# A change to a kernel

A Trainium2 kernel in Tile. Each change is traced through the code before it is run; then its result is given, and at the end why.

## The inputs

The reference program's inputs, by name, type and shape:

~~~text
x: float32 [8, 56, 56, 192]
L0_conv_p_w: float32 [576, 192]
L0_conv_p_b: float32 [576]
L0_conv_q_w: float32 [576, 192]
L0_conv_q_b: float32 [576]
L0_conv_v_w: float32 [576, 192]
L0_conv_v_b: float32 [576]
L0_conv_o_w: float32 [192, 576]
L0_conv_o_b: float32 [192]
L0_conv_slope: float32 [1, 576]
L0_conv_t1_w0: float32 [32, 1]
L0_conv_t1_b0: float32 [32]
L0_conv_t1_ws: float32 [3, 32, 32]
L0_conv_t1_bs: float32 [3, 32]
L0_conv_t1_wo: float32 [576, 32]
L0_conv_t1_bo: float32 [576]
L0_conv_t2_w0: float32 [32, 1]
L0_conv_t2_b0: float32 [32]
L0_conv_t2_ws: float32 [3, 32, 32]
L0_conv_t2_bs: float32 [3, 32]
L0_conv_t2_wo: float32 [576, 32]
L0_conv_t2_bo: float32 [576]
L1_conv_p_w: float32 [576, 192]
L1_conv_p_b: float32 [576]
L1_conv_q_w: float32 [576, 192]
L1_conv_q_b: float32 [576]
L1_conv_v_w: float32 [576, 192]
L1_conv_v_b: float32 [576]
L1_conv_o_w: float32 [192, 576]
L1_conv_o_b: float32 [192]
L1_conv_slope: float32 [1, 576]
L1_conv_t1_w0: float32 [32, 1]
L1_conv_t1_b0: float32 [32]
L1_conv_t1_ws: float32 [3, 32, 32]
L1_conv_t1_bs: float32 [3, 32]
L1_conv_t1_wo: float32 [576, 32]
L1_conv_t1_bo: float32 [576]
L1_conv_t2_w0: float32 [32, 1]
L1_conv_t2_b0: float32 [32]
L1_conv_t2_ws: float32 [3, 32, 32]
L1_conv_t2_bs: float32 [3, 32]
L1_conv_t2_wo: float32 [576, 32]
L1_conv_t2_bo: float32 [576]
L2_conv_dw_kernel: float32 [7, 7, 1, 192]
L2_conv_dw_bias: float32 [192]
L2_conv_ln_gamma: float32 [192]
L2_conv_ln_beta: float32 [192]
L2_conv_w0: float32 [192, 768]
L2_conv_b0: float32 [768]
L2_conv_w1: float32 [768, 192]
L2_conv_b1: float32 [192]
L2_conv_gamma: float32 [192]
L3_conv_Wq: float32 [192, 192]
L3_conv_Wk: float32 [192, 192]
L3_conv_Wv: float32 [192, 192]
L3_conv_Wfc: float32 [192, 192]
L3_conv_bfc: float32 [192]
L3_conv_pos_embedding: float32 [13, 13]
~~~

## The kernel

This version passes the check below. Parts that the changes do not touch are left out, as marked.

~~~python
import math
from contextlib import ExitStack
import numpy as np
import concourse.bacc as bacc
import concourse.bass as bass
import concourse.tile as tile
from concourse import mybir
from concourse.bass_utils import run_bass_kernel_spmd
from concourse.masks import make_identity
F32 = mybir.dt.float32
AF = mybir.ActivationFunctionType
ALU = mybir.AluOpType
AX = mybir.AxisListType
PSUM = bass.MemoryType.PSUM
DRAM = bass.MemoryType.DRAM
ENGINES = {mybir.EngineType.PE, mybir.EngineType.Activation, mybir.EngineType.DVE}
B, H, W, C = 8, 56, 56, 192
T = H * W
HALF = [slice(0, 64), slice(64, 128)]
TT = 448
NT = T // TT
D1 = 576
DC = 64
GN_EPS = 1e-5
def view(ap, offset, dims):
    return bass.AP(ap.tensor, ap.offset + offset, [ap.ap[0], *dims])
class Net:
    def __init__(self, ctx, tc, dram, inputs):
        self.tc, self.nc, self.dram, self.inp = tc, tc.nc, dram, inputs
        nc = self.nc
        self.const = ctx.enter_context(tc.tile_pool(name="const", bufs=1))
        self.ident = self.const.tile([128, 128], F32, name="ident")
        make_identity(nc, self.ident)
        self.pmat = self.const.tile([128, 6, 128], F32, name="pmat")
        nc.sync.dma_start(self.pmat, inputs["pmat"])
        self.gneps = self.const.tile([128, 1], F32, name="gneps")
        nc.gpsimd.memset(self.gneps, GN_EPS)
        ps = ctx.enter_context(tc.tile_pool(name="ps", bufs=4, space=PSUM))
        self.bank2 = lambda: ps.tile([128, 2, 512], F32, name="bank2")
        self.norms = []
    def pair_gn_tile(self, name):
        return self.const.tile([128, B // 2, 3, 2], F32, name=name)
    def pair_gn_finish(self, st, gn, j):
        nc, pool = self.nc, self.const
        mv = pool.tile([128, 3, 2], F32, name="gn_mv", bufs=2)
# ... lines 46 to 60 left out
        mean = pool.tile([128, 3], F32, name="gn_mean", bufs=2)
        nc.vector.tensor_copy(mean, grouped(mv[:, :, 0]))
        dev = pool.tile([128, 3], F32, name="gn_dev", bufs=2)
# ... lines 64 to 67 left out
        std = pool.tile([128, 3], F32, name="gn_std", bufs=2)
        nc.scalar.activation(std, grouped(dev), AF.Sqrt, bias=self.gneps)
        nc.vector.reciprocal(gn[:, j, :, 0], std)
        nc.vector.scalar_tensor_tensor(
            gn[:, j, :, 1], mean, -1.0, gn[:, j, :, 0], ALU.mult, ALU.mult
        )
    def norm_part(self):
        while self.norms:
            try:
                next(self.norms[0])
                return
            except StopIteration:
                self.norms.pop(0)
    def all_norms(self):
        while self.norms:
            self.norm_part()
            if self.norms:
                yield -1.0
    def load_pair(self, to, xs, j, tok):
        self.nc.sync.dma_start(to, xs[j, :, :, tok].rearrange("k p t -> p k t"))
    def store_pair(self, xs, j, tok, of):
        self.nc.gpsimd.dma_start(xs[j, :, :, tok].rearrange("k p t -> p k t"), of)
    def store_samples(self, xs, j, tok, of):
        for s in range(2):
            self.nc.gpsimd.dma_start(xs[j + 4 * s, 0:128, tok], of[:, s, :])
            self.nc.gpsimd.dma_start(xs[j + 4 * s, 128:C, tok], of[HALF[s], 2, :])
    def decay_tables(self, L, p, tables):
        nc, inp = self.nc, self.inp
        tv = p.tile([32, 111], F32, name="tv", bufs=1)
        nc.sync.dma_start(tv, inp["tvec"])
        pows = []
        for c in range(5):
            m = min(128, D1 - 128 * c)
            sl = p.tile([128, 1], F32, name="sl")
# ... lines 102 to 104 left out
            pw = p.tile([128, 64], F32, name="pw", bufs=5)
            nc.gpsimd.memset(pw[:m, 0:1], 1.0)
            n = 1
            while n < 64:
# ... lines 109 to 112 left out
                if n < 64:
                    sq = p.tile([128, 1], F32, name="sl")
# ... lines 115 to 117 left out
        for d in range(2):
            t = f"{L}_t{d + 1}"
            w0 = p.tile([32, 2], F32, name="w0")
            nc.sync.dma_start(w0[:, 0:1], inp[f"{t}_w0"])
            nc.sync.dma_start(w0[:, 1:2], inp[f"{t}_b0"])
            ws = p.tile([32, 3, 32], F32, name="ws")
            nc.sync.dma_start(ws, inp[f"{t}_ws"])
            bs = p.tile([32, 3], F32, name="bs")
            nc.sync.dma_start(bs, inp[f"{t}_bs"])
            wo = p.tile([32, D1], F32, name="wo")
            nc.sync.dma_start(wo, inp[f"{t}_wo"])
            bo = p.tile([128, 5], F32, name="bo")
            nc.sync.dma_start(bo, inp[f"{t}_bo"])
            h = p.tile([32, 111], F32, name="h")
            nc.vector.tensor_scalar(h, tv, w0[:, 0:1], w0[:, 1:2], ALU.mult, ALU.add)
            nc.vector.tensor_scalar(h, h, 0.0, None, ALU.max)
            for i in range(3):
                hp = self.bank2()[:32, 0, :111]
                nc.tensor.matmul(hp, ws[:, i, :], h, start=True, stop=True)
                h = p.tile([32, 111], F32, name="h")
                nc.vector.tensor_scalar(h, hp, bs[:, i : i + 1], 0.0, ALU.add, ALU.max)
            for c in range(5):
                m = min(128, D1 - 128 * c)
                ap = self.bank2()[:, 0, :111]
                nc.tensor.matmul(
                    ap[:m], wo[:, 128 * c : 128 * c + m], h, start=True, stop=True
                )
                a = p.tile([128, 112], F32, name="a")
# ... lines 146 to 157 left out
    def input_stats(self, xs, gn, j0, p):
        nc = self.nc
        for j in (j0, j0 + 1):
            st = self.tp.tile([128, 3, 14, 6], F32, name="st", bufs=2)
            for t in range(NT):
                x = p.tile([128, 3, TT], F32, name="x", bufs=7)
                self.load_pair(x, xs, j, slice(t * TT, (t + 1) * TT))
                for k in range(3):
                    nc.vector.bn_stats(st[:, k, t, :], x[:, k, :])
            self.norms.append(self.pair_gn_finish(st[:, :, :NT], gn, j))
            for more in self.all_norms():
                pass
    def tno_qv(self, L, j0, xs, gn, qv):
        nc, p, inp = self.nc, self.tp, self.inp
        GT = 256
        if j0 == 0:
            self.wq = self.wqp.tile([128, 3, 2 * D1], F32, name="wq", bufs=1)
# ... lines 175 to 177 left out
        def load(g):
            t0, n = g * GT, min(GT, T - g * GT)
            x = p.tile([128, 2, 3, GT], F32, name="t6")
            of = xs[j0 : j0 + 2, :, :, t0 : t0 + n].rearrange("j k p t -> p (j k) t")
            nc.sync.dma_start(x[:, :, :, :n].rearrange("p j k t -> p (j k) t"), of)
            return x, t0, n
        def normalize(x, t0, n):
            for j in range(2):
                for k in range(3):
                    nc.scalar.activation(
                        x[:, j, k, :n],
                        x[:, j, k, :n],
                        AF.Identity,
                        bias=gn[:, j0 + j, k, 1:2],
                        scale=gn[:, j0 + j, k, 0:1],
                    )
        def unit(x, s, m, c0, n, z):
# ... lines 195 to 213 left out
        def multiply(m, n, z, at, c0):
# ... lines 215 to 218 left out
            prod = p.tile([128, 4, DC * 4], F32, name="t4")
# ... lines 220 to 222 left out
            stores[:] = [
                lambda: nc.sync.dma_start(
                    qv[2 * n0 : 2 * n0 + 2 * k, at : at + m, :].rearrange("n t e -> t n e"),
                    prod[:m, :k].rearrange("p n (h e) -> p (n h) e", h=2),
# ... lines 227 to 233 left out
        yield from self.all_norms()
        normalize(*loaded[0])
        late = None
        for g in range(groups):
            x, t0, n = loaded.pop(0)
            for s in range(0, n, 128):
                m = min(128, n - s)
                for c0 in range(0, 2 * D1, 512):
                    k = min(512, 2 * D1 - c0)
                    if late is not None:
                        multiply(*late)
                    if c0 == 1024 and s + 128 >= n and g + 1 < groups:
                        normalize(*loaded[0])
                    z = p.tile([128, 512, 4], F32, name="t8")
                    unit(x, s, m, c0, k, z)
# ... lines 249 to 252 left out
        multiply(*late)
        stores[0]()
    def tno_toeplitz(self, j0, tables, qv, o):
        nc, p = self.nc, self.tz
        PR = H // 2
        def load(n):
            blk, d = divmod(n, 2)
            q = p.tile([128, H, 128], F32, name="q", bufs=2)
            if d == 0:
                for half, eng in ((0, nc.sync), (1, nc.scalar)):
                    of = qv[2 * blk + half, :T].rearrange("(h w) e -> w h e", w=W)
                    eng.dma_start(q[64 * half : 64 * half + W], of)
            else:
                of = qv[2 * blk : 2 * blk + 2].rearrange("n (h w) e -> (n h) (w e)", w=W)
                nc.scalar.dma_start(q.rearrange("p i e -> p (i e)"), of)
            return q
        def matrices(n):
            blk, d = divmod(n, 2)
            tab = tables[d]
            for half in range(2):
                at = tab.offset + (blk * DC + 32 * half) * 112
                src = bass.AP(tab.tensor, at, [[1, H], [112, 32], [1, H]])
                to = self.tms[n % 2][64 * half : 64 * half + H, : 32 * H]
                nc.scalar.dma_start(to.rearrange("p (c w) -> p c w", w=H), src)
        def along(n, q, ot, g):
            tm = self.tms[n % 2]
            pt = self.bank2()
            for j in range(4):
                c = 4 * g + j
                for s in range(2):
                    for r in range(2):
                        rows = slice(64 * r, 64 * r + 56)
                        nc.tensor.matmul(
                            pt[64 * s : 64 * s + 64, r, j * 112 : (j + 1) * 112],
                            tm[rows, c * H : c * H + 64],
                            q[rows, PR * s : PR * s + PR, 4 * c : 4 * c + 4],
                            start=True,
                            stop=True,
                        )
            nc.scalar.copy(
                view(ot, 4 * g, [[112 * 32, 2], [32, 112], [1, 4]]),
                view(pt, 0, [[512, 2], [1, 112], [112, 4]]),
            )
        def turned(d, ot, s, r, i0, n):
            pz = self.bank2().rearrange("p k (i q) -> p (k i) q", q=128)
            for i in range(n):
                at = (r * PR + i0 + i) * 128
                nc.tensor.transpose(pz[:, i, :120], ot[:120, at : at + 128], self.ident[:120, :120])
            if d == 0:
                to = view(s, r * T + i0 * W + 55, [[W, n], [PR * W, 2], [-1, W]])
                nc.vector.tensor_copy(to, view(pz, 0, [[128, n], [64, 2], [1, 56]]))
            else:
                to = view(s, r * T + 55 * W + i0, [[-W, H], [PR, 2], [1, n]])
                nc.vector.tensor_add(to, to, view(pz, 0, [[1, 56], [64, 2], [128, n]]))
        def store(blk, s, half):
            for b in range(4):
                part, row = divmod(blk * DC + 32 * half, 128)
                if part < 4:
                    part += b // 2 * 4
                else:
                    part, row = 8, row + b // 2 * 64
                to = o[j0 + b % 2, part, row : row + 32, :]
                nc.gpsimd.dma_start(to, s[32 * b : 32 * b + 32, half, :])
        NS = 2 * (D1 // DC)
        loaded = []
        for n in range(2):
            loaded.append(load(n))
            matrices(n)
        yield 8.0
        late = []
        for n in range(NS):
            blk, d = divmod(n, 2)
            q = loaded.pop(0)
            ot = p.tile([128, 2 * PR * 128], F32, name="ot", bufs=1)
            if d == 0:
                s = p.tile([128, 2, T], F32, name="s", bufs=1)
            for g in range(8):
                along(n, q, ot, g)
                if g % 4 == 3:
                    if g == 7 and n + 2 < NS:
                        loaded.append(load(n + 2))
                        matrices(n + 2)
                    yield 3.2
                    for f in late:
                        store(*f)
                    late = []
            for u in range(8):
                turned(d, ot, s, u // 4, u % 4 * 7, 7)
                if u % 4 == 3:
                    yield 3.2
                    for f in late:
                        store(*f)
                    late = [(blk, s, u // 4)] if d == 1 else []
        for f in late:
            store(*f)
    def tno_out(self, L, j0, xs, gn, o, ys, gn_next):
        nc, p, inp = self.nc, self.tp, self.inp
        N = 224
        if j0 == 0:
            self.wo = p.tile([128, 2 * D1 + 5 * C + 7], F32, name="wo", bufs=1)
        wo = self.wo
        pw = wo[:, : 2 * D1].rearrange("p (k c) -> p k c", k=2)
        ow = wo[:, 2 * D1 : 2 * D1 + 5 * C].rearrange("p (k c) -> p k c", k=5)
        pb, ob = wo[:, 2 * D1 + 5 * C : -2], wo[:, -2:]
        for to, name in ((pw, "pw"), (ow, "ow"), (pb, "pb"), (ob, "ob")) if j0 == 0 else ():
            nc.sync.dma_start(to, inp[f"{L}_{name}"])
        def load_x(j, t):
            x = p.tile([128, 3, 2 * N], F32, name="t6")
            self.load_pair(x, xs, j, slice(t * N, (t + 2) * N))
            return x
        def load_s(j, t):
            s = p.tile([128, 9, N], F32, name="t8")
            nc.sync.dma_start(s, o[j, :, :, t * N : (t + 1) * N].rearrange("k p t -> p k t"))
            return s
        def normalize(j, x):
            xn = p.tile([128, 3, N], F32, name="t4")
            for k in range(3):
                nc.vector.tensor_scalar(
                    xn[:, k, :], x[:, k, :], gn[:, j, k, 0:1], gn[:, j, k, 1:2], ALU.mult, ALU.add
                )
            return xn
        def step(now, before, after):
            if now:
                xn, s = now[5], now[3]
                gs = [self.bank2() for i in range(2)]
            if before:
                g = before[3]
            P = self.bank2()
            po2, rem = P[:, 0, 256 : 256 + N], P[:, 1, 256 : 256 + N]
            mm = nc.tensor.matmul
            if now:
                for c in range(4):
                    for b in range(2):
                        mm(
                            gs[c // 2][:, b, c % 2 * 256 : c % 2 * 256 + N],
                            pw[:, 0, 128 * c : 128 * c + 128],
                            xn[:, b],
                            start=c % 2 == 0,
                            stop=False,
                        )
            if before:
                for c in range(4):
                    for b in range(2):
                        mm(P[:, b, :N], ow[:, c, 0:128], g[:, 4 * b + c], start=c == 0, stop=False)
            if now:
                for c in range(4):
                    for b in range(2):
                        mm(
                            gs[c // 2][:, b, c % 2 * 256 : c % 2 * 256 + N],
                            pw[HALF[b], 1, 128 * c : 128 * c + 128],
                            xn[HALF[b], 2],
                            start=False,
                            stop=c % 2 == 1,
                        )
            if before:
                for b in range(2):
                    mm(P[:, b, :N], ow[HALF[b], 4, 0:128], g[HALF[b], 8], start=False, stop=b == 1 and not now)
            if now:
                for b in range(2):
                    mm(rem[HALF[b]], pw[:, 0, 512:D1], xn[:, b], start=not before, stop=False)
            if before:
                for c in range(4):
                    for b in range(2):
                        mm(po2[HALF[b]], ow[:, c, 128:C], g[:, 4 * b + c], start=False, stop=False)
            for b in range(2):
                if now:
                    mm(rem[HALF[b]], pw[HALF[b], 1, 512:D1], xn[HALF[b], 2], start=False, stop=True)
                if before:
                    e = 1 - b
                    mm(po2[HALF[e]], ow[HALF[e], 4, 128:C], g[HALF[e], 8], start=False, stop=True)
            if now:
                for i in range(2):
                    pg = p.tile([128, 2, 2, N], F32, name="t4")
                    for c in range(2):
                        nc.scalar.activation(
                            pg[:, c],
                            view(gs[i], c * 256, [[512, 2], [1, N]]),
                            AF.Silu,
                            bias=pb[:, 2 * i + c : 2 * i + c + 1],
                        )
                    gates.append(pg)
            if before:
                j, t, x, g, st, _ = before
                y = g[:, 0:3]
                nc.vector.scalar_tensor_tensor(
                    y[:, 0:2], P[:, :, :N], ob[:, 0:1], x[:, 0:2], ALU.add, ALU.add
                )
                nc.vector.scalar_tensor_tensor(y[:, 2], po2, ob[:, 1:2], x[:, 2], ALU.add, ALU.add)
                self.store_pair(ys, j, slice(t * N, (t + 1) * N), y)
            if now:
                pg = p.tile([128, N], F32, name="t1", bufs=1)
                nc.scalar.activation(pg, rem, AF.Silu, bias=pb[:, 4:5])
                gates.append(pg)
            return normalize(*after) if after else None
        gates = []
        def gate(s):
            for i in range(2):
                to = view(s, 2 * i * N, [[N, 2], [4 * N, 2], [1, N]])
                nc.vector.tensor_mul(to, to, gates[i])
            nc.vector.tensor_mul(s[:, 8], s[:, 8], gates[2])
            gates.clear()
        def numbers(j, t, y, st):
            for k in range(3):
                nc.vector.bn_stats(st[:, k, t, :], y[:, k, :])
            if t == T // N - 1:
                self.norms.append(self.pair_gn_finish(st, gn_next, j))
        tiles = [(j, t) for j in (j0, j0 + 1) for t in range(T // N)]
        before = None
        x2 = load_x(*tiles[0])
        s = load_s(*tiles[0])
        yield 0.0
        xn = normalize(j0, x2[:, :, :N])
        done = None
        for n, (j, t) in enumerate(tiles):
            self.norm_part()
            if before:
                gate(before[3])
            if done:
                numbers(*done)
            if t == 0:
                st = p.tile([128, 3, T // N, 6], F32, name="st", bufs=2)
            x = x2[:, :, t % 2 * N : t % 2 * N + N]
            now = (j, t, x, s, st, xn)
            after = None
            if n + 1 < len(tiles):
                if t % 2 == 0 and n + 2 < len(tiles):
                    x2_next = load_x(*tiles[n + 2])
                s = load_s(*tiles[n + 1])
                if t % 2:
                    x2 = x2_next
                at = (t + 1) % 2 * N
                after = tiles[n + 1][0], x2[:, :, at : at + N]
            xn = step(now, before, after)
            if before:
                done = *before[:2], before[3][:, 0:3], before[4]
            before = now
            yield 10.7
        gate(before[3])
        numbers(*done)
        step(None, before, None)
        numbers(*before[:2], before[3][:, 0:3], before[4])
    @staticmethod
    def weave(lane, steps=None, after=None, given=0.0, lo=0.04, hi=0.92, begin=0.9):
        total, done, gave = sum(t for _, t in lane), 0.0, 0.0
        following = [gen for gen, _ in lane[1:]] + [after]
        for (gen, t), then in zip(lane, following):
            end = done + begin * t
            for dt in gen:
                if dt is None:
                    continue
                if dt < 0:
                    gave += next(steps, 0.0) if steps is not None else 0.0
                done += max(dt, 0.0)
                if done > end and then is not None:
                    if then is after:
                        for more in steps or ():
                            pass
                    if next(then) is not None:
                        then = None
                want = (done / total - lo) / (hi - lo) * given
                while steps is not None and gave < want:
                    more = next(steps, None)
                    if more is None:
                        break
                    gave += max(more, 0.0)
        for more in steps or ():
            pass
    @staticmethod
    def part(gen, t):
        for dt in gen:
            yield dt
            t -= dt
            if t <= 0:
                return
    def tno_layers(self, x0, x1, x2, gn, last):
        tc, nc = self.tc, self.nc
        LS = ("L0", "L1")
        tables = [
            [self.dram.tile([D1, 112], F32, name=f"{L}_tab{d}") for d in range(2)] for L in LS
        ]
        qvs = {
            j0: self.dram.tile([D1 // 32, 64 * W, 128], F32, name=f"qv{j0}") for j0 in (0, 2)
        }
        o = [self.dram.tile([B // 2, 9, 128, T], F32, name=f"{L}_sum") for L in LS]
        x = (x0, x1, x2)
        with ExitStack() as ctx, ExitStack() as wqp:
            self.wqp = wqp.enter_context(tc.tile_pool(name="wqp", bufs=1, side="right"))
            self.tp = ctx.enter_context(tc.tile_pool(name="tp", bufs=3))
            Q = lambda i, j0: self.tno_qv(LS[i], j0, x[i], gn[i], qvs[j0])
            O = lambda i, j0: self.tno_out(LS[i], j0, x[i], gn[i], o[i], x[i + 1], gn[i + 1])
            TZ = lambda i, j0: self.tno_toeplitz(j0, tables[i], qvs[j0], o[i])
            QT, OT, TZT = 25 * 2.25 * 5.3, 28 * 10.7, 8 + 72 * 3.2
            with tc.tile_pool(name="tab", bufs=2) as tab:
                self.input_stats(x0, gn[0], 0, tab)
                self.decay_tables("L0", tab, tables[0])
                first = Q(0, 0)
                for n in range(20):
                    next(first)
                self.input_stats(x0, gn[0], 2, tab)
                none = tab.tile([112, 512], F32, name="none", bufs=1)
                nc.gpsimd.memset(none, 0.0)
                for qv in qvs.values():
                    to = qv[:, T:].rearrange("n (p k) e -> p n (k e)", p=112)
                    nc.gpsimd.dma_start(to, view(none, 0, [[0, D1 // 32], [1, 512]]))
                self.decay_tables("L1", tab, tables[1])
                lanes = [[(first, QT)], [(Q(0, 2), QT)], [(O(0, 0), OT), (Q(1, 0), QT)]]
                lanes += [[(O(0, 2), OT), (Q(1, 2), QT)], [(O(1, 0), OT)], [(O(1, 2), OT)]]
                self.weave(lanes[0], after=lanes[1][0][0])
            in_order = tc.manual_schedule(engines=ENGINES)
            with tc.tile_pool(name="tz", bufs=1) as self.tz, in_order:
                self.tms = []
                for i in range(2):
                    tm = self.tz.tile([120, 32 * H + 8], F32, name=f"tm{i}")
                    nc.gpsimd.memset(tm, 0.0)
                    self.tms.append(tm)
                for n, tz in enumerate((TZ(0, 0), TZ(0, 2), TZ(1, 0), TZ(1, 2))):
                    self.weave(lanes[n + 1], tz, lanes[n + 2][0][0], TZT)
                    if n == 2:
                        wqp.close()
            rest = last()
            with tc.manual_schedule(engines=ENGINES):
                self.weave(lanes[5], **rest)
    HB = 32
    def conv_pool(self, p):
        self.cv = p
        self.xts = []
        for i in range(2):
            xt = p.tile([113, H // 2 + 1, DC, 4], F32, name=f"xt{i}", bufs=1)
            self.nc.gpsimd.memset(xt[96:113], 1.0)
            self.nc.gpsimd.memset(xt[:112, 0], 0.0)
            self.xts.append(xt)
    def conv(self, L, j0, xs, gn, yd):
        nc, p, inp = self.nc, self.cv, self.inp
        PR = H // 2
        PO = PR + 1
        def load(part, t):
            x = p.tile([128, 4, TT], F32, name="x", bufs=2)
            tok = slice(t * TT, (t + 1) * TT)
            if part:
                nc.sync.dma_start(x[:, 0:2], xs[j0 : j0 + 2, 2, :, tok].rearrange("j p t -> p j t"))
            else:
                for j in range(2):
                    of = xs[j0 + j, 0:2, :, tok].rearrange("s p t -> p s t")
                    nc.sync.dma_start(x[:, 2 * j : 2 * j + 2], of)
            return x
        def matrices(i):
            cm = p.tile([128, 4, 4, 112], F32, name="cm", bufs=3)
            nc.sync.dma_start(cm.rearrange("p c k w -> p (c k w)"), inp[f"{L}_cm"][i])
            return cm
        def tokens(part, t, x):
            n = 1 if part else 2
            for i in range(2 * n):
                j, k = (i, 2) if part else (i // 2, i % 2)
                nc.scalar.activation(
                    x[:, i, :],
                    x[:, i, :],
                    AF.Identity,
                    bias=gn[:, j0 + j, k, 1:2],
                    scale=gn[:, j0 + j, k, 0:1],
                )
            for i in range(0, 4, 2):
                pt = self.bank2()
                for r in range(2):
                    for k in range(2 * n):
                        nc.tensor.transpose(
                            pt[:112, r, k * 128 : (k + 1) * 128],
                            x[:, k, (i + r) * 112 : (i + r + 1) * 112],
                            self.ident,
                        )
                for k in range(n):
                    to = self.xts[k][:112, 4 * t + i + 1 : 4 * t + i + 3]
                    of = view(pt[:112], 64 * k, [[512, 2], [1, DC], [64 * n, 4]])
                    if k:
                        nc.scalar.copy(to, of)
                    else:
                        nc.vector.tensor_copy(to, of)
        def group(i, cm, xt, y):
            pc = self.bank2()[:112, 0]
            c = 4 * i % DC
            for e in range(4):
                for n, k in enumerate((1, 2, 0, 3)):
                    m0, m1 = 2 if k == 0 else 0, min(PO, PR + 2 - k)
                    nc.tensor.matmul(
                        pc[:, 128 * e + 4 * m0 : 128 * e + 4 * m1],
                        cm[:113, e, k, :],
                        xt[:, m0 - 1 + k : m1 - 1 + k, c + e, :],
                        start=n == 0 and e == 0,
                        stop=n == 3 and e == 3,
                    )
            nc.scalar.copy(
                view(y, 4 * i % self.HB, [[self.HB, 4 * PO], [1, 4]]),
                view(pc, 0, [[1, 4 * PO], [128, 4]]),
            )
        tiles = [(part, t) for part in range(2) for t in range(NT)]
        xq, cq = [load(*tiles[0])], [matrices(0)]
        yield 0.0
        cq += [matrices(1), matrices(2)]
        done = 0
        def turn():
            nonlocal done
            for t in range(NT):
                if done + 1 < len(tiles):
                    xq.append(load(*tiles[done + 1]))
                part = tiles[done][0]
                tokens(*tiles[done], xq.pop(0))
                done += 1
                yield 0.9 if part else 1.8
        yield from self.all_norms()
        for blk in range(C // DC):
# ... lines 662 to 664 left out
            for i in range(blk * DC // 4, (blk + 1) * DC // 4):
                if 4 * i % self.HB == 0:
                    y = p.tile([112, PO, 4, self.HB], F32, name="y", bufs=1)
# ... lines 668 to 676 left out
    CONV_TIME = NT * (1.8 + 0.9) + C // 4 * 2.1
    MLP_TIME = NT * 2 * 28.4
    def mlp_pool(self, L, p):
        nc, inp = self.nc, self.inp
        self.ml = p
        one = lambda name, shape: p.tile(shape, F32, name=name, bufs=1)
# ... lines 683 to 691 left out
    def mlp(self, xs, yd, ys, gn_next, gnd, second):
        nc, ey = self.nc, self.ey
        HB = self.HB
        NH = C // HB
        Z = (0, 2, 1)
        def load(half, t):
            y = ey.tile([112, NH, 4, 4 * HB], F32, name="y")
            n = 4 * 4 * HB
            of = yd[half][:, :, t * n : (t + 1) * n].rearrange("h p e -> p h e")
            nc.sync.dma_start(y.rearrange("p h m e -> p h (m e)"), of)
            mv = ey.tile([112, 4, 4, 2], F32, name="mv")
            rstd = ey.tile([112, 4, 4], F32, name="rstd")
            return y, mv, rstd
        of = lambda y, m, b: view(y, (m * 4 + b) * HB, [[16 * HB, NH], [1, HB]])
        def stats(y, mv, rstd, m0, m1):
            for m in range(m0, m1):
                for b in range(4):
                    st = ey.tile([112, 6], F32, name="ln_st", bufs=4)
                    nc.vector.bn_stats(st, of(y, m, b))
                    nc.vector.bn_aggr(mv[:, m, b, :], st)
        def root(y, mv, rstd):
            nc.scalar.activation(rstd, mv[:, :, :, 1], AF.Sqrt, bias=lneps[:112])
            nc.vector.reciprocal(rstd, rstd)
        def normalize(to, y, mv, rstd, m0, m1):
            for m in range(m0, m1):
                for b in range(4):
                    for at, h, n in ((192, 4, 2), (256, 0, 4)) if b % 2 else ((0, 0, 6),):
                        nc.vector.tensor_scalar(
                            to[:, m, b // 2, at : at + HB * n].rearrange("p (h c) -> p h c", c=HB),
                            view(y, ((h * 4 + m) * 4 + b) * HB, [[16 * HB, n], [1, HB]]),
                            mv[:, m, b, 0:1],
                            rstd[:, m, b : b + 1],
                            ALU.subtract,
                            ALU.mult,
                        )
        def place():
            return ey.tile([112, 4, 2, 2 * C], F32, name="yn")
        def channels(j, y):
            z = p.tile([128, 3, TT], F32, name="z")
# ... lines 731 to 741 left out
        def expand(z, n):
            h = p.tile([128, 2, 2, TT], F32, name="h", bufs=4)
# ... lines 744 to 761 left out
        def pieces(t):
            return [(0, (8 * t - 1) * W, TT)] if t else [(0, 55 * W, W), (W, 0, TT - W)]
        def residual(t, j):
            x = p.tile([128, 3, TT], F32, name="x")
            for to, at, n in pieces(t):
                self.load_pair(x[:, :, to : to + n], xs, j, slice(at, at + n))
            return x
        def norm(st, j):
            yield from self.pair_gn_finish(st, gn_next, j)
            to = gnd[j // 2]
            for s in range(2):
                at = (j % 2 + 2 * s) * C
                nc.gpsimd.dma_start(to[at : at + 128, :], gn_next[:, j, s, :])
                nc.gpsimd.dma_start(to[at + 128 : at + C, :], gn_next[HALF[s], j, 2, :])
        def finish(t, j, x, o, st):
            nc.vector.tensor_add(x, x, o)
            for k in range(3):
                nc.vector.bn_stats(st[:, k, t, :], x[:, k, :])
            for of, at, n in pieces(t):
                self.store_samples(ys, j, slice(at, at + n), x[:, :, of : of + n])
            if t == NT - 1:
                self.norms.append(norm(st, j))
        tiles = [(half, t) for half in range(2) for t in range(NT)]
        y = load(*tiles[0])
        yield None
        lneps = self.const.tile([128, 1], F32, name="lneps")
# ... lines 788 to 793 left out
        yn = place()
        normalize(yn, *y, 0, 4)
        yield 0.0
        p, w0, b0, w1, vec = self.ml, self.w0, self.b0, self.w1, self.vec
        z = channels(0, yn)
        for i, (half, t) in enumerate(tiles):
            if t == 0:
                sts = [self.const.tile([128, 3, NT, 6], F32, name=f"mst{j}", bufs=1) for j in range(2)]
            ahead = i + 1 < len(tiles)
            for j in range(2):
# ... lines 804 to 809 left out
                for n in range(3):
# ... lines 811 to 815 left out
                    if ahead and j == 1 and n == 0:
                        root(*y)
                        yn = place()
                        normalize(yn, *y, 0, 2)
                    if ahead and j == 1 and n == 1:
                        normalize(yn, *y, 2, 4)
                po = self.bank2()
                for c in range(6):
# ... lines 824 to 827 left out
                o = p.tile([128, 3, TT], F32, name="o", bufs=1)
# ... lines 829 to 845 left out
    def attention(self, L, xs, gn3, gnd, ys, vd):
        nc, tc, inp = self.nc, self.tc, self.inp
        HT = T // 8
        LT, MT = 4 * W, 3 * W
        ST = 2 * W
        HR = HT * 6
        WR = 49
        NG = 3
        p = self.at1
        if True:
            one = lambda name, shape: p.tile(shape, F32, name=name, bufs=1)
            bank2 = self.bank2
            gr = [one(f"gr{i}", [128, 4, 2]) for i in range(2)]
            def load_gr(i):
                for half in HALF:
                    nc.sync.dma_start(gr[i][half], gnd[i].rearrange("(b c) s -> c b s", c=C)[128:C])
# ... lines 862 to 880 left out
            NE = 4
# ... lines 882 to 911 left out
            def load(b, hh):
                ra = p.tile([128, 4, 7, W], F32, name="ra", bufs=3)
                rb = p.tile([128, 4, 4, W], F32, name="rb", bufs=3)
                rows(b, hh, ra, rb, (xs, nc.sync.dma_start), 0)
                return ra, rb
            def normalize(b, ra, rb):
                ja, sa = b % 4, b // 4
                gb = gr[ja // 2][:, ja % 2 + 2 * sa]
                for c, n, c2 in ((3, 53, 0), (0, 3, 53)):
                    nc.vector.tensor_scalar(
                        view(xa, c2, [[W, 28], [1, n]]),
                        view(ra, c, [[W, 28], [1, n]]),
                        gn3[:, ja, sa, 0:1],
                        gn3[:, ja, sa, 1:2],
                        ALU.mult,
                        ALU.add,
                    )
                    nc.scalar.activation(
                        view(xb, c2, [[W, 16], [1, n]]),
                        view(rb, c, [[W, 16], [1, n]]),
                        AF.Identity,
                        bias=gb[:, 1:2],
                        scale=gb[:, 0:1],
                    )
            def project(b, hh):
                v = p.tile([128, 4, 24, 32], F32, name="v", bufs=3)
                tok = lambda i: i * (T // 4) + hh * HT
                for i in range(4):
                    pv = bank2()
                    for s in range(4):
                        nc.tensor.matmul(
# ... lines 943 to 945 left out
                            start=s % 2 == 0,
                            stop=False,
                        )
                    for s in (0, 2, 1, 3):
                        th = s // 2
                        at = i * LT + th * W + s % 2 * ST
                        nc.tensor.matmul(
                            pv[:ST, th, s % 2 * C : (s % 2 + 1) * C],
                            xb[HALF[th], at : at + ST],
                            ws[2][HALF[th], 1, :],
                            start=False,
                            stop=s % 2 == 1,
                        )
                    vs = p.tile([ST, 4, C], F32, name="vs", bufs=2)
# ... lines 960 to 983 left out
                for m in range(2):
                    f = self.at2.tile([128, HR + 16], F32, name=f"f{m}", bufs=2)
                    if m == 0:
                        nc.gpsimd.memset(f[:, HR:], 0.0)
                    for j0 in range(0, 6, 2):
                        pq = bank2()
                        for part in range(2):
                            for j in range(2):
                                for th, n in ((0, LT), (1, MT)):
                                    for i in range(4):
                                        at = 32 * (j0 + j)
                                        nc.tensor.matmul(
                                            pq[32 * i : 32 * i + 32, th, j * LT : j * LT + n],
# ... lines 997 to 1003 left out
                        for th, n in ((0, LT), (1, MT)):
                            to = view(f, th * LT * 6 + j0, [[6, n], [1, 2]])
                            of = view(pq, th * 512, [[1, n], [LT, 2]])
                            if th:
                                nc.scalar.copy(to, of)
                            else:
                                nc.vector.tensor_copy(to, of)
                        if (m, j0) != (1, 4):
                            yield
                    fs.append(f)
                return v, fs[0], fs[1]
            def scores(hh, g, i, qf, kf):
                s = bank2()
                for n in range(8):
                    for half in range(2):
                        for c in range(2):
                            qd = slice(32 * (i + 2 * c), 32 * (i + 2 * c) + 32)
                            u = (16 * g + 8 * half + n) * WR
                            nc.tensor.matmul(
                                s[64 * half : 64 * half + 64, c, n * WR : (n + 1) * WR],
                                qf[qd, u : u + 64],
                                kf[qd, u : u + WR],
                                start=True,
                                stop=True,
                            )
                var = {0: 1, 3: 2}.get((2 * i + 3 * hh + g) % 4, 0)
# ... lines 1030 to 1041 left out
                mx = p.tile([128, 16], F32, name="mx", bufs=6)
# ... lines 1043 to 1046 left out
            def divide(e):
                e3 = e.rearrange("p c n k -> p (c n) k")[:, :, :WR]
                sm = p.tile([128, 16], F32, name="sm", bufs=6)
                nc.vector.tensor_reduce(sm, e3, AX.X, ALU.add)
                nc.vector.reciprocal(sm, sm)
                nc.gpsimd.tensor_mul(e3, e3, view(sm, 0, [[1, 16], [0, WR]]))
            def turned(e, i):
# ... lines 1054 to 1061 left out
                et = self.at2.tile([113, 8, 113], F32, name="et", bufs=3)
# ... lines 1063 to 1068 left out
            def weighted(g, i, et, v, po):
                for m in range(4):
                    for half in range(2):
                        for c in range(2):
                            for par in range(2):
# ... lines 1074 to 1076 left out
                                nc.tensor.matmul(
                                    po[32 * qr : 32 * qr + 32, par, u * WR : (u + 1) * WR],
                                    v[at, qr, 8 * g + u, :],
                                    et[at, 4 * c + m, 64 * half : 64 * half + WR],
                                    start=True,
                                    stop=True,
                                )
            def sixths(g, po, ot, oj):
                nc.vector.tensor_copy(
                    view(ot, 16 * WR * g, [[WR, 2], [2 * WR, 8], [1, WR]]),
                    view(po, 0, [[512, 2], [WR, 8], [1, WR]]),
                )
                t0, t1 = 16 * WR * g // 6, 16 * WR * (g + 1) // 6
                nc.scalar.copy(
                    view(oj, t0, [[HT, 6], [1, t1 - t0]]), view(ot, 6 * t0, [[1, 6], [6, t1 - t0]])
                )
            def out(b, hh, ra, rb, oj):
                for k, raw, n in ((0, ra, 7), (1, rb, 4)):
# ... lines 1095 to 1117 left out
                    if k == 0:
                        yield
                rows(b, hh, ra, rb, (ys, lambda t, d: nc.sync.dma_start(d, t)), 1)
            def step(gen):
                try:
                    next(gen)
                except StopIteration as end:
                    return end.value
                return None
            units = [(b, hh) for b in (0, 1, 4, 5, 2, 3, 6, 7) for hh in range(2)]
            raws = {0: load(*units[0])}
            yield 0.0
            normalize(units[0][0], *raws[0])
            raws[1] = load(*units[1])
            gen = project(*units[0])
# ... lines 1133 to 1136 left out
            for i in range(NE):
                e = self.at2.tile([128, 2, 8, 64], F32, name=f"e{i}", bufs=1)
# ... lines 1139 to 1141 left out
            while now is None:
                now = step(gen)
            normalize(units[1][0], *raws[1])
            late = None
            order = ((0, 0, 0, 0), (0, 1, 0, 1), (0, 0, 0, 0))
            for n in range(len(units) + 1):
# ... lines 1148 to 1152 left out
                for g in range(NG):
                    if g == 1 and n:
                        outs = out(*units[n - 1], *raws.pop(n - 1), oj)
                    def give(at):
                        if order[g][at] and outs is not None:
                            step(outs)
                        elif not order[g][at] and gen is not None:
                            return step(gen)
                        return now
                    es = []
                    for i in range(2):
# ... lines 1164 to 1167 left out
                        if n < len(units):
                            divide(es[i])
                    if late is not None:
                        g_late, es_late, v_late = late
                        ets = [turned(e, i) for i, e in enumerate(es_late)]
                    now = give(2)
                    if late is not None:
                        if g_late == 0:
                            ot = self.at2.tile([128, HR], F32, name="ot", bufs=1)
                            oj = self.at2.tile([128, 6, HT], F32, name="oj", bufs=1)
                        po = bank2()
                        weighted(g_late, 0, ets[0], v_late, po)
                    now = give(3)
                    if late is not None:
                        weighted(g_late, 1, ets[1], v_late, po)
                        sixths(g_late, po, ot, oj)
# ... lines 1184 to 1190 left out
                    if g == 2 and n + 2 < len(units):
                        normalize(units[n + 2][0], *raws[n + 2])
def acts(dram, name, shape=(C, T)):
    return [dram.tile(list(shape), F32, name=f"{name}_{b}") for b in range(B)]
def _col5(v):
    return np.concatenate([v, np.zeros(64, v.dtype)]).reshape(5, 128).T
def pairs(x):
    a, b = x[: B // 2], x[B // 2 :]
    return np.stack([a[:, :128], b[:, :128], np.concatenate([a[:, 128:], b[:, 128:]], 1)], 1)
def tno_arrays(L, g):
    a = {}
    lay = lambda n: np.stack([g(f"q_{n}").T, g(f"v_{n}").T], -2).reshape(-1, 2, D1 // DC, DC)
    flat = lambda v: v.swapaxes(1, 2).reshape(-1, 2 * D1)
    twice = lambda v: np.stack([v[:128], np.concatenate([v[128:], v[128:]])], 1)
    a[f"{L}_qv"] = twice(flat(lay("w")))
    a[f"{L}_qvb"] = np.broadcast_to(flat(lay("b")), (128, 2 * D1))
# ... lines 1207 to 1221 left out
def convnext_arrays(L, g):
    twice = lambda v: np.stack([v[:128], np.concatenate([v[128:], v[128:]])], 1)
    dwk = g("dw_kernel").reshape(7, 7, C)
    cm = np.zeros((C, 4, 2, W, 2, W), np.float32)
    at = np.arange(W)
# ... lines 1227 to 1234 left out
    cm = cm.reshape(C // 4, 4, 4, 112, 112).transpose(0, 3, 1, 2, 4).reshape(C // 4, 112, -1)
# ... lines 1236 to 1245 left out
def attention_arrays(L, g):
    twice = lambda v: np.stack([v[:128], np.concatenate([v[128:], v[128:]])], 1)
    a = {f"{L}_{n}": twice(g(n)) for n in ("Wq", "Wk", "Wv")}
    a[f"{L}_Wfc"] = g("Wfc")
    a[f"{L}_bfc"] = twice(g("bfc")[:, None])[:, :, 0]
    at = np.arange(49)
    by = at[None] // 7 - at[:, None] // 7 + 6, at[None] % 7 - at[:, None] % 7 + 6
    pos = np.zeros((128, 49), np.float32)
    pos[0:49] = pos[64:113] = g("pos_embedding")[by]
    a[f"{L}_pos"] = pos
    return a
def masks():
    off = np.float32(-1e30)
    at = np.arange(49)
    parted = lambda late: np.where(late[:, None] == late[None], np.float32(0.0), off)
    lower, right = parted(at // 7 >= 4), parted(at % 7 >= 4)
    m = np.zeros((128, 3, 8, 49), np.float32)
    m[0:49, 1, 7] = right
    m[64:113, 2] = lower[:, None]
    return m
def const_arrays():
    lag = np.arange(111)
    tvec = np.where(lag < 55, -(lag + 1), lag - 55).astype(np.float32)
    at = np.arange(128)
    parts = [(at * 0, at), (at * 0 + 1, at), (at // 64, 128 + at % 64)]
    same = lambda i, o: (parts[i][0][:, None] == parts[o][0]) & (
        parts[i][1][:, None] // 6 == parts[o][1] // 6
    )
# ... lines 1274 to 1280 left out
def kernel(**inputs):
    g = lambda L: lambda n: np.asarray(inputs[f"{L}_conv_{n}"])
    x = np.asarray(inputs["x"])
    arrays = {
# ... lines 1285 to 1291 left out
    arrays = {f"in_{n}": np.ascontiguousarray(a) for n, a in arrays.items()}
    nc = bacc.Bacc("TRN2", target_bir_lowering=False, num_devices=1)
    inp = {
        n[3:]: nc.dram_tensor(n, a.shape, F32, kind="ExternalInput").ap() for n, a in arrays.items()
    }
    out = nc.dram_tensor("out", (B, C, T), F32, kind="ExternalOutput").ap()
    with tile.TileContext(nc) as tc, ExitStack() as ctx:
        dram = ctx.enter_context(tc.tile_pool(name="dram", bufs=1, space=DRAM))
        net = Net(ctx, tc, dram, inp)
        gn = [net.pair_gn_tile(f"gn{i}") for i in range(4)]
        gnd = [dram.tile([B // 2 * C, 2], F32, name=f"gnd{i}") for i in range(2)]
        x0 = inp["x"]
        x1, x2 = (dram.tile([B // 2, 3, 128, T], F32, name=f"x{i}") for i in (1, 2))
        x3 = dram.tile([B, C, T], F32, name="x3")
        vd = acts(dram, "vd", (T, C))
        yd = [dram.tile([C // net.HB, 112, H // 2 * 4 * net.HB], F32, name=f"yd{j0}") for j0 in (0, 2)]
        convs = [net.conv("L2", j0, x2, gn[2], yd[j0 // 2]) for j0 in (0, 2)]
        def second():
            for more in convs[1]:
                pass
        mlp = net.mlp(x2, yd, x3, gn[3], gnd, second)
        pool = lambda name, **kw: tc.tile_pool(name=name, reuse_waits="tile", **kw)
        with ExitStack() as right, ExitStack() as cv:
            def last():
                net.ey = right.enter_context(pool("ey", bufs=1, side="right"))
                net.conv_pool(cv.enter_context(pool("cv", bufs=2, side="right")))
                return dict(
                    steps=convs[0], after=mlp, given=net.CONV_TIME, lo=0.08, hi=0.8, begin=0.82
                )
            net.tno_layers(x0, x1, x2, gn, last)
            with pool("ml", bufs=2) as ml:
                net.mlp_pool("L2", ml)
# ... lines 1324 to 1329 left out
                net.at1 = right.enter_context(pool("at1", bufs=2, side="right"))
                attention = net.attention("L3", x3, gn[3], gnd, [out[b] for b in range(B)], vd)
                def head():
                    for dt in attention:
                        if dt is None:
                            return
                        yield dt
# ... lines 1337 to 1345 left out
~~~

## The check

Each version is built for the chip and then run in the instruction-level simulator with its race detector on. The run must end, and the outputs must be finite and agree with the reference within bounds. A version can fail by a data race, a semaphore race, a deadlock, NaN or inf, wrong values, a read of memory that it has not written, or a refusal by the build. The simulator fills memory that was never written with NaN and refuses most reads of bytes that still belong to an earlier tile. Tile gives a tile its slot at its first write; tiles of one tag take their slots in the order in which the code first writes them, while other ready work may be reordered; a deadlock over slots is found when the kernel is built. The race detector takes semaphore waits and drains, with what follows from them, as order. Queue order serves between TensorE's matmuls and transposes, except in the row-tile case below; on another engine it does not order a compute instruction's write after an earlier compute instruction's read, whatever the distance. It also counts as data races, when nothing orders them, two engines on one PSUM bank and 32-partition quadrant, reads included; two matmuls from different row tiles of one tiling mode into one bank and quadrant; and two Pool instructions in which different Q7 cores both read or both write the same 16 partitions, the cores being counted from each operand's start partition. A wait on an engine's compute instruction covers its earlier compute instructions. Most reads of SBUF or PSUM bytes last written under another tensor's name are refused, padding included.

## Change 1, to the kernel above

~~~diff
--- before.py
+++ after.py
@@ -345,7 +345,7 @@
                     late = [(blk, s, u // 4)] if d == 1 else []
         for f in late:
             store(*f)
-    def tno_out(self, L, j0, xs, gn, o, ys, gn_next):
+    def tno_out(self, L, j0, xs, gn, o, ys, gn_next, early):
         nc, p, inp = self.nc, self.tp, self.inp
         N = 224
         if j0 == 0:
@@ -460,8 +460,12 @@
         before = None
         x2 = load_x(*tiles[0])
         s = load_s(*tiles[0])
+        if early:
+            yield None
+            xn = normalize(j0, x2[:, :, :N])
         yield 0.0
-        xn = normalize(j0, x2[:, :, :N])
+        if not early:
+            xn = normalize(j0, x2[:, :, :N])
         done = None
         for n, (j, t) in enumerate(tiles):
             self.norm_part()
@@ -539,7 +543,7 @@
             self.wqp = wqp.enter_context(tc.tile_pool(name="wqp", bufs=1, side="right"))
             self.tp = ctx.enter_context(tc.tile_pool(name="tp", bufs=3))
             Q = lambda i, j0: self.tno_qv(LS[i], j0, x[i], gn[i], qvs[j0])
-            O = lambda i, j0: self.tno_out(LS[i], j0, x[i], gn[i], o[i], x[i + 1], gn[i + 1])
+            O = lambda i, j0, early=True: self.tno_out(LS[i], j0, x[i], gn[i], o[i], x[i + 1], gn[i + 1], early)
             TZ = lambda i, j0: self.tno_toeplitz(j0, tables[i], qvs[j0], o[i])
             QT, OT, TZT = 25 * 2.25 * 5.3, 28 * 10.7, 8 + 72 * 3.2
             with tc.tile_pool(name="tab", bufs=2) as tab:
@@ -556,7 +560,7 @@
                     nc.gpsimd.dma_start(to, view(none, 0, [[0, D1 // 32], [1, 512]]))
                 self.decay_tables("L1", tab, tables[1])
                 lanes = [[(first, QT)], [(Q(0, 2), QT)], [(O(0, 0), OT), (Q(1, 0), QT)]]
-                lanes += [[(O(0, 2), OT), (Q(1, 2), QT)], [(O(1, 0), OT)], [(O(1, 2), OT)]]
+                lanes += [[(O(0, 2), OT), (Q(1, 2), QT)], [(O(1, 0), OT)], [(O(1, 2, False), OT)]]
                 self.weave(lanes[0], after=lanes[1][0][0])
             in_order = tc.manual_schedule(engines=ENGINES)
             with tc.tile_pool(name="tz", bufs=1) as self.tz, in_order:
~~~

### Trace

1. Hunks, in order.
 - `tno_out` gains the parameter `early`.
 - The prologue: with `early`, the generator yields None after `load_x` and `load_s`, then runs `normalize(j0, x2[:, :, :N])`, then yields 0.0. Otherwise `normalize` stays after the 0.0. This touches tag `t4` (pool `tp`, bufs=3), reads `x2` (tag `t6`) and `gn`, and places three DVE `tensor_scalar` instructions earlier.
 - The lambda `O` passes `early=True` by default.
 - `lanes[5]` uses `O(1, 2, False)`.

2. How does `weave` drive the extra yield? After `done > end`, `if next(then) is not None: then = None` keeps `then` alive on None. The first call does the loads, the call at the next counted Q yield does `normalize` and gets 0.0, and then `then = None`. A second call needs one more yield of Q. QT = 25*2.25*5.3 = 298.1, so the last tenth is 29.8, which is several yields (the yield line is left out). If the second call were missed, the next weave would resume the generator behind the None, so `normalize` would still run before the loop uses `xn`. Closed.

3. Does calling the `after` branch twice harm the steps? `for more in steps or (): pass` drains TZ on the first call; an exhausted generator gives nothing on the second. `next(steps, None)` then gives None and breaks. The drain still precedes `load_s`, so `o` is written in code before it is read.

4. Which generator precedes each O? Lane 1: Q(0,2), then O(0,0). Lane 2: O(0,0), Q(1,0), then O(0,2). Lane 3: O(0,2), Q(1,2), then O(1,0). Lane 4: O(1,0), then O(1,2). Every early O starts in the tail of a Q; only O(1,2) follows an O, and it has `early=False`, so its order is the old one.

5. Who writes `gn` before the early read? O(0,0) and O(0,2) read gn[0], filled by `input_stats`, which drains `all_norms` for j 0..3. O(1,0) reads gn[1] at j=0. Its finish was appended by O(0,0) at t=13 and drained by Q(1,0)'s `yield from self.all_norms()`, two lanes earlier. Closed by that line.

6. Slots of `t4`. The early `xn` holds one of three until the first `step`. Can Q's remaining products still get slots? `multiply` writes one `prod` and replaces `stores[:]`, so the visible code holds at most one deferred store. Pending product 1 + new product 1 + `xn` 1 = 3. For prod k+2, the store of prod k is already traced, because the list would otherwise lose it. The exact call is in left-out lines, but both placements give at most two products. No cycle from the printed lines.

7. Does the first O step still fit? It takes `xn` plus two `pg` tiles in `t4`: three. The next `normalize(*after)` comes after all matmuls reading `xn` have been traced, so its slot frees. The last prod is released by the final `stores[0]()`, traced before O's loop. An early `xn` for O(1,2) would have been live beside O(1,0)'s three, but the False argument excludes this.

8. DVE is in `manual_schedule`, so an early `normalize` blocks later DVE work until the `x2` DMA lands. Could that DMA wait for a `t6` slot that only later Q work frees? T = 12*256 + 64, so 13 groups and 25 units of 128 tokens. The threshold is 22.5 units, in group 11 (units 22 and 23). Then x11 and x12 are live and no further group is left to load, so `x2` is the third tile and takes x10's slot, whose reads are traced earlier. Even if skipped leading yields delay the start, fewer Q tiles are live. The dependency points backwards; no deadlock follows.

9. `t8`: `s` is loaded at the same point as before; one late `z`, one new `z` and `s` make three. `normalize` does not read `s`, so DVE does not wait on it.

10. Operands: `tensor_scalar` reads SBUF `x2`, with [128,1] fp32 scalars from `gn`, and writes SBUF `xn`; all start at partition 0. The Trainium skill says the DVE drain does not make a same-engine read-after-write safe, but Tile's tracked dependencies supply the waits for `gn`. Slot size: `xn` has 2688 bytes per partition against 4096 for `prod`, so no growth. No PSUM is touched.

11. `wqp.close()` after lane 3 concerns only `wqp`; `xn` and `x2` live in `tp`, which stays open. The early normalization reads nothing from `wo`.

12. Forecast: no fault was found. The riskiest new access is the write of `xn` into `t4` amid Q's products, under fixed DVE order. It closes by the single deferred store in `stores[:]` and by `O(1, 2, False)`. The left-out store call and Q's load lines leave a small deadlock risk.

Verdict before the run: it passes the check (chance of passing: 86 in 100).

### Result

The version passed the check. It also gave the right result on a Trainium2 chip.

## Why change 1 passed

A near version deadlocked:

~~~text
DeadlockException: Deadlock detected!
Tile t4_29739 (needed by I-29740, InstTensorScalarPtr from kernel.py::370) is waiting for a slot of tag 't4' (without tag= or offset=, a tile's tag is its name) of pool 'tp' (bufs=3); all of that tag's slots are held by t4_29724, t4_29727, t4_29735.
Tile t6_29989 (needed by I-29990, InstDMACopy from kernel.py::87) is waiting for a slot of tag 't6' (without tag= or offset=, a tile's tag is its name) of pool 'tp' (bufs=3); all of that tag's slots are held by t6_29280, t6_29669, t6_29870.
[cut]
~~~

From that version to this one:

~~~diff
--- before.py
+++ after.py
@@ -346,5 +346,5 @@
         for f in late:
             store(*f)
-    def tno_out(self, L, j0, xs, gn, o, ys, gn_next):
+    def tno_out(self, L, j0, xs, gn, o, ys, gn_next, early):
         nc, p, inp = self.nc, self.tp, self.inp
         N = 224
@@ -461,7 +461,10 @@
         x2 = load_x(*tiles[0])
         s = load_s(*tiles[0])
-        yield None
-        xn = normalize(j0, x2[:, :, :N])
+        if early:
+            yield None
+            xn = normalize(j0, x2[:, :, :N])
         yield 0.0
+        if not early:
+            xn = normalize(j0, x2[:, :, :N])
         done = None
         for n, (j, t) in enumerate(tiles):
@@ -541,5 +544,5 @@
             self.tp = ctx.enter_context(tc.tile_pool(name="tp", bufs=3))
             Q = lambda i, j0: self.tno_qv(LS[i], j0, x[i], gn[i], qvs[j0])
-            O = lambda i, j0: self.tno_out(LS[i], j0, x[i], gn[i], o[i], x[i + 1], gn[i + 1])
+            O = lambda i, j0, early=True: self.tno_out(LS[i], j0, x[i], gn[i], o[i], x[i + 1], gn[i + 1], early)
             TZ = lambda i, j0: self.tno_toeplitz(j0, tables[i], qvs[j0], o[i])
             QT, OT, TZT = 25 * 2.25 * 5.3, 28 * 10.7, 8 + 72 * 3.2
@@ -558,5 +561,5 @@
                 self.decay_tables("L1", tab, tables[1])
                 lanes = [[(first, QT)], [(Q(0, 2), QT)], [(O(0, 0), OT), (Q(1, 0), QT)]]
-                lanes += [[(O(0, 2), OT), (Q(1, 2), QT)], [(O(1, 0), OT)], [(O(1, 2), OT)]]
+                lanes += [[(O(0, 2), OT), (Q(1, 2), QT)], [(O(1, 0), OT)], [(O(1, 2, False), OT)]]
                 self.weave(lanes[0], after=lanes[1][0][0])
             in_order = tc.manual_schedule(engines=ENGINES)
~~~

The place most easily broken is tag `t4` of pool `tp`, which has `bufs=3`. In `tno_out`, one `step` leaves three such tiles live: two `pg` tiles, read only by `gate` in the next trip, and the next `xn` from `normalize(*after)`. An early `xn` of a following O is a fourth.

The near version ran `normalize` after `yield None` for every O, including O(1,2), which starts inside O(1,0). Its message shows this: t4_29739 is needed by an InstTensorScalarPtr, while t4_29724, t4_29727 and t4_29735 hold all three slots. By the spacing of the ids these are likely the two `pg` tiles and O(1,0)'s next `xn`. `manual_schedule(engines=ENGINES)` keeps DVE in code order, so the `gate` multiplies that free the `pg` tiles wait behind I-29740. The t6 wait on the load is likely a follow-on.

`[(O(1, 2, False), OT)]` with `if not early:` moves that `normalize` past the yield, into the last `weave`, after O(1,0) has traced its final `gate`. The other three O generators start inside a Q, whose printed code defers one store in `stores[:]`, so two `prod` tiles and `xn` make three. The deciding rule, that a tile waits while all slots of its tag are held, comes from the message; the fixed DVE order comes from the code.

The trace in hindsight. The forecast was right. Step 7 decided it, with step 4: an early `xn` of O(1,2) would be live "beside O(1,0)'s three", exactly what the near version's message shows, and only O(1,2) follows an O.

Step 5 is false in "two lanes earlier": the early read for O(1,0) falls in lane 3 while Q(1,0) runs in lane 2, one lane earlier. The order still holds. Step 5 also names only the latest drain: O(0,0) calls `self.norm_part()` on every trip, so the finish of j=0, appended with about twelve trips left, is likely drained there already, and `all_norms` in Q(1,0) closes whatever remains.

Recounted and right: 13 groups, 25 units, 22.5 units, 2688 against 4096 bytes.

Steps 6 and 8 rested on left-out lines of `tno_qv`, the store call and the prefetch. The pass settles both doubts as to deadlock.

To carry over. When a generator's tile is written earlier, inside whichever generator runs before it, count the live tiles of its tag for each distinct predecessor, including those whose last reader comes later on an engine held in code order.
